# A change to a kernel

A Trainium2 kernel in raw Bass. Each change is traced through the code before it is run; then its result is given, and at the end why.

## The inputs

From the reference program:

~~~python
kernel_name = 'mk_flamingo_gated_d4_seqx_r8_492d82'
~~~

The reference program's inputs, by name, type and shape:

~~~text
x: float32 [4, 512, 128]
ctx_1024: float32 [4, 77, 128]
mask_BxS2_bk0: bool [4, 77]
mask_BxS2_ff1: float32 [4, 77]
mask_Bx1xSxS2_ik1: int32 [4, 1, 512, 77]
g_xattn: float32 [4]
g_ffn: float32 [4]
L0_xattn_ln_x_g: float32 [128]
L0_xattn_ln_x_b: float32 [128]
L0_xattn_ln_l_g: float32 [128]
L0_xattn_ln_l_b: float32 [128]
L0_xattn_q_gamma: float32 [64]
L0_xattn_k_gamma: float32 [64]
L0_xattn_W_q: float32 [128, 128]
L0_xattn_W_kv: float32 [128, 256]
L0_xattn_W_out: float32 [128, 128]
L0_xattn_b_out: float32 [128]
L0_ffn_Wg: float32 [128, 8]
L0_ffn_bg: float32 [8]
L0_ffn_W0: float32 [8, 128, 512]
L0_ffn_b0: float32 [8, 512]
L0_ffn_W1: float32 [8, 128, 512]
L0_ffn_b1: float32 [8, 512]
L0_ffn_W2: float32 [8, 512, 128]
L0_ffn_b2: float32 [8, 128]
L1_xattn_Wq: float32 [128, 128]
L1_xattn_bq: float32 [128]
L1_xattn_Wk: float32 [128, 128]
L1_xattn_bk: float32 [128]
L1_xattn_Wv: float32 [128, 128]
L1_xattn_bv: float32 [128]
L1_xattn_Wo: float32 [128, 128]
L1_xattn_bo: float32 [128]
L1_ffn_router_w: float32 [128, 8]
L1_ffn_router_b: float32 [8]
L1_ffn_w1: float32 [8, 128, 512]
L1_ffn_b1: float32 [8, 512]
L1_ffn_w2: float32 [8, 512, 128]
L1_ffn_b2: float32 [8, 128]
L2_xattn_Wq: float32 [128, 128]
L2_xattn_bq: float32 [128]
L2_xattn_Wk: float32 [128, 128]
L2_xattn_bk: float32 [128]
L2_xattn_Wv: float32 [128, 128]
L2_xattn_bv: float32 [128]
L2_xattn_Wp: float32 [128, 128]
L2_xattn_bp: float32 [128]
L2_ffn_W_fc: float32 [512, 128]
L2_ffn_ln_w: float32 [512]
L2_ffn_ln_b: float32 [512]
L2_ffn_W_proj: float32 [128, 512]
L3_xattn_Wq: float32 [128, 128]
L3_xattn_bq: float32 [128]
L3_xattn_Wk: float32 [128, 128]
L3_xattn_bk: float32 [128]
L3_xattn_Wv: float32 [128, 128]
L3_xattn_bv: float32 [128]
L3_xattn_Wo: float32 [128, 128]
L3_xattn_bo: float32 [128]
L3_ffn_w_gate: float32 [352, 128]
L3_ffn_w_up: float32 [352, 128]
L3_ffn_w_down: float32 [128, 352]
~~~

## The kernel

This version passes the check below. Parts that the changes do not touch are left out, as marked.

~~~python
from contextlib import ExitStack
import numpy as np
import concourse.bass as bass
from concourse import mybir
F32 = mybir.dt.float32
U32 = mybir.dt.uint32
I32 = mybir.dt.int32
U8 = mybir.dt.uint8
BF16 = mybir.dt.bfloat16
ALU = mybir.AluOpType
ACT = mybir.ActivationFunctionType
AX = mybir.AxisListType
B, S, D = 4, 512, 128
CTX = 77
P = 128
TB = S // P
NT = B * TB
T = B * S
H0, DH0 = 2, 64
H, DH = 16, 8
# ... lines 21 to 25 left out
ROWS = H * CTX
RC = -(-ROWS // P)
HALF = H // 2
# ... lines 29 to 59 left out
def flamingo_kernel(nc, x_in, ctx_in, mask0_in, mask3_in, cols_in, rows_in, mats_in, hmask_in, vmask_in, wr_in,
                    e0_w0_in, e0_w1_in, e0_w2_in, e0_b0_in, e0_b1_in, e0_b2_in, e1_w1_in, e1_w2_in, e1_b2_in,
                    ids_in, fc_in, proj_in, gu_in, down_in, xs_rows, ys_rows, xn_rows, y_rows, out):
    with ExitStack() as ctx:
        def sb(name, shape, dt=F32):
# ... lines 65 to 67 left out
        ps = ctx.enter_context(nc.psum_tensor("ps", [P, 8, 512], F32))
# ... lines 69 to 99 left out
        bias1_f = bias1[:, :, :, :].rearrange("p b j k -> p b (j k)")
        cap3 = sb("cap3", [P, NT, CTX])
        resc = sb("resc", [P, 5, D])
        tg = sb("tg", [P, 8])
        tgs = sb("tgs", [P, 1])
# ... lines 105 to 140 left out
        before = sb("before", [P, TB + 1, E])
# ... lines 142 to 168 left out
        sc_sb = wb[:, 0:6, :].rearrange("p a b -> p (a b)")[:, 0:2 * ROWS].rearrange("p (t r) -> p t r", t=2)
        rT = wc[:, 0:5, :, :].rearrange("p a b c -> p (a b c)").rearrange("p (t c q) -> p t c q", t=2, c=RC)
        qT = sb("qT", [P, S])
        mx = sb("mx", [P, 2, H])
        rden = sb("rden", [P, H])
        osb = sb("osb", [P, TB, D])
        oT = sb("oT", [P, S])
# ... lines 176 to 194 left out
        def mat(name):
            return mats[:, MAT[name], :]
        ident = mat("ident")
        def bank(k, n=512, p=P):
            return ps[0:p, k, 0:n]
# ... lines 200 to 206 left out
        xn_ready, xT_ready, xnT_ready = sem("xn_ready"), sem("xT_ready"), sem("xnT_ready")
# ... lines 208 to 211 left out
        a0 = {n: sem("a0_" + n) for n in ["qkv", "qkvc", "ss", "rs", "qkn", "qkT", "qkTc", "s", "mx", "p", "pT",
# ... lines 213 to 219 left out
        att = [None] + [{n: sem(f"att{l}_" + n) for n in ["q", "qc", "s", "sb", "mx", "sub", "t", "p", "pv", "on",
# ... lines 221 to 229 left out
        def wait(eng, s, value):
            if isinstance(value, int) and value <= 0:
                return
            eng.wait_ge(s, value)
# ... lines 234 to 271 left out
        def after(s, b, last):
            return (s, b + 1) if not last else (s + 1, 0)
# ... lines 274 to 321 left out
        def _(pool):
            steps = Steps(pool, pool_step)
            def power(n, ready, done, count, at=0):
                wait(pool, ready, count)
                pool.tensor_tensor(rstd[:, at:at + n], ve[:, at:at + n], mhalf[:, at:at + n], ALU.pow)\
                    .then_inc(done, 1)
            def build_kbd(l, b):
                pool.tensor_tensor(kbd_h[:, bass.ds(b * H, H), :],
                                   kT[:, l - 1, b, :].unsqueeze(1).to_broadcast([P, H, CTX]),
                                   hmask[:, :].unsqueeze(2).to_broadcast([P, H, CTX]), ALU.mult)\
# ... lines 332 to 339 left out
            for b in range(B):
                ins = pool.tensor_copy(kbd_h[:, b * H:b * H + H, :],
                                       ctxT[:, b, :].unsqueeze(1).to_broadcast([P, H, CTX]))
# ... lines 343 to 352 left out
            def stage0(b, last):
                ln(*after(0, b, last))
# ... lines 355 to 358 left out
            def plain(s):
                over_batches(pool, steps, lambda b, last: ln(*after(s, b, last)))
            def attention(s, l):
                a = att[l]
                def shift(b, i):
                    if l == 2:
                        return
                    for hf in range(2):
                        pool.wait_ge(a["mx"], b * 2 * TB + (2 * i + hf + 1))
                        v = sc_sb[:, i % 2, hf * HALF * CTX:(hf + 1) * HALF * CTX].rearrange("p (h k) -> p h k", h=HALF)
                        m = mx[:, i % 2, hf * HALF:(hf + 1) * HALF]
# ... lines 370 to 387 stand in the diff
                else:
                    over_batches(pool, steps, body)
            pool.wait_ge(x1["zero"], 48)
            ln(1, 1)
            for b in range(B):
                if b + 2 < B:
                    ln(1, b + 2)
                pool.wait_ge(x0["at"], b + 1)
                for i in range(TB * b, TB * b + TB):
                    for k in range(TOP):
                        at = bass.IndirectOffsetOnAxis(ap=xs_at[:, i, k:k + 1], axis=0)
# ... lines 399 to 401 left out
            for j in range(NS):
                if j >= RING:
                    pool.wait_ge(x0["tx"], j - RING + 1)
                at = bass.IndirectOffsetOnAxis(ap=tile_at[:, j:j + 1], axis=0)
# ... lines 406 to 408 left out
            def back(b):
                wait(pool, x0["back"], b * (TB * TOP * 16))
                for i in range(b * TB, b * TB + TB):
                    for k in range(TOP):
                        at = bass.IndirectOffsetOnAxis(ap=ys_at[:, i, k:k + 1], axis=0)
                        pool.indirect_dma_start(y_back[:, i, k, :], None, ys_rows[:, :], at)\
                            .then_inc(x0["back"], 16)
            back(0)
# ... lines 417 to 421 left out
            def fetch(e):
                pool.wait_ge(x1["ix"], e + 1)
                wait(pool, x1["T"], e - 1)
                for j in range(SLOT_TILES):
                    at = bass.IndirectOffsetOnAxis(ap=slot_row[:, e, j:j + 1], axis=0)
# ... lines 427 to 430 left out
            for e in range(E):
# ... lines 432 to 434 left out
                wait(pool, x1["added"], e * SLOT_TILES * 16)
                for j in range(SLOT_TILES):
                    at = bass.IndirectOffsetOnAxis(ap=slot_row[:, e, j:j + 1], axis=0)
# ... lines 438 to 443 left out
            def stage5(b, last):
                hidden(b, 1)
                ln(*after(5, b, last))
# ... lines 447 to 456 left out
        def _(pe):
            def transpose_xn(s, b):
                pe.wait_ge(xn_ready, b + (s * B + 1))
                k = b + s * B
                if not (isinstance(k, int) and k == 0):
                    pe.wait_ge(xnT_ready, k)
                for i in range(TB):
                    src = xn0[:, bass.ds(b * TB + i, 1), :].rearrange("p a d -> p (a d)") if s == 1 else xn[:, i, :]
                    ins = pe.transpose(ps[:, 7, i * P:(i + 1) * P], src, ident)
                ins.then_inc(xT_ready, 1)
# ... lines 467 to 494 left out
            for b in range(B):
# ... lines 496 to 500 left out
                for c in range(RC):
                    h0 = FIRST_HEAD[c]
                    ins = pe.matmul(ps[:, 2 * b + c // 7, c % 7 * 72:c % 7 * 72 + 72],
                                    kbd[:, b * ROWS + c * P:b * ROWS + (c + 1) * P],
                                    mats[:, MAT["wv1"]:MAT["wv3"] + 1:4, h0 * DH:(h0 + WIN) * DH],
# ... lines 506 to 508 left out
            for b in range(B):
                ins = pe.transpose(ps[:, 0, b * CTX:(b + 1) * CTX], qkn[0:CTX, b, 0, :], ident[0:CTX, 0:CTX])
# ... lines 511 to 514 left out
            def att0(b, last):
                a = a0
                pe.wait_ge(a["qkn"], b + 1)
                for t in range(2):
                    for i in range(TB):
                        ins = pe.transpose(ps[:, 4 + t, i * P:(i + 1) * P], qkn[:, i, t, :], ident)
                    ins.then_inc(a["qkT"], 1)
                pe.wait_ge(a["qkTc"], b * 2 + 2)
                def scores(u):
                    i, h = u // 2, u % 2
                    if u >= 2:
                        pe.wait_ge(a["p"], b * 8 + (u - 1))
                    q = qT0[:, i * P:(i + 1) * P]
                    pe.matmul(ps[:, 2 * h, 512 - CTX:512], q,
                              kc0[:, h, bass.ds(b, 1), :].rearrange("p a k -> p (a k)"), start=True, stop=True)
                    pe.matmul(ps[:, 2 * h + 1, :], q, kT0[:, h, :], start=True, stop=True)\
                        .then_inc(a["s"], 1)
                def turn(u):
                    h = u % 2
                    pe.wait_ge(a["p"], b * 8 + (u + 1))
                    if u >= 1:
                        pe.wait_ge(a["pTv"], b * 8 + u)
                        pe.wait_ge(a["pTa"], b * 8 + u)
                    for c in range(TB):
                        pe.transpose(ps[:, 4, c * P:(c + 1) * P], p0[:, h, CTX + c * P:CTX + (c + 1) * P], ident)
                    pe.transpose(ps[0:CTX, 5, 0:P], p0[:, h, 0:CTX], ident).then_inc(a["pT"], 1)
                def values(u):
                    i, h = u // 2, u % 2
                    pe.wait_ge(a["pTv"], b * 8 + (u + 1))
                    pe.wait_ge(a["pTa"], b * 8 + (u + 1))
                    o = ps[:, 6, i * P + h * DH0:i * P + (h + 1) * DH0]
                    for c in range(TB):
                        pe.matmul(o, pT0[:, h, c, :],
                                  v0[:, bass.ds(b * TB + c, 1), h * DH0:(h + 1) * DH0].rearrange("p a d -> p (a d)"),
                                  start=(c == 0), stop=False)
                    pe.matmul(o, pT0[0:CTX, h, TB, :],
                              vc0[:, bass.ds(b, 1), h * DH0:(h + 1) * DH0].rearrange("p a d -> p (a d)"),
                              start=False, stop=True).then_inc(a["pv"], 1)
                scores(0)
                scores(1)
                for u in range(8):
                    turn(u)
                    if u + 2 < 8:
                        scores(u + 2)
                    if u == 3:
                        transpose_xn(*after(0, b, last))
                    if u >= 4 and not last:
                        if u == 4:
                            pe.wait_ge(xnT_ready, b + 2)
                        else:
# ... lines 565 to 580 stand in the diff
            pe.wait_ge(pre_act, 6)
            transpose_xn(0, 0)
            pe.wait_ge(xnT_ready, 1)
            for i in range(TB):
                qkv0(0, i, i)
            over(att0)
            def logits(m, b):
                for i in range(TB):
                    ins = pe.matmul(ps[:, 6, i * E:(i + 1) * E], xnT[:, i * P:(i + 1) * P], wr[:, m * E:(m + 1) * E],
                                    start=True, stop=True)
                ins.then_inc(router["logits"], 1)
            def route0(b, last):
                pe.wait_ge(xnT_ready, b + (B + 1))
# ... lines 594 to 597 left out
                pe.matmul(ps[:, 5, 0:TB * E], mat("lower"), gts[:, 0:TB * E], start=True, stop=False)
                pe.matmul(ps[:, 5, 0:TB * E], mat("ones"), before[:, 0:TB, :].rearrange("p i e -> p (i e)"),
# ... lines 600 to 604 left out
            pe.matmul(ps[:, 5, 0:E], mat("ones"), before[:, TB, :], start=True, stop=True).then_inc(x0["cnt"], 1)
            def turn_x(base, k):
                pe.wait_ge(x0_got[k % RING], base * (16 // RING) + (k // RING + 1) * 16)
                pe.transpose(ps[:, 5, 0:P], xt[:, k % RING, :], ident).then_inc(x0["tx"], 1)
            def up0(base, k):
                e = pe.value_load(tile_e[0:1, bass.ds(base + k, 1)], min_val=0, max_val=E - 1)
                pe.wait_ge(x0["txc"], base + (k + 1))
                pe.matmul(bank(k % 2), xtT[:, k % 2, :], wa[:, bass.ds(e, 1), :].rearrange("p a n -> p (a n)"),
                          start=True, stop=True)
                pe.matmul(bank(2 + k % 2), xtT[:, k % 2, :], wb[:, bass.ds(e, 1), :].rearrange("p a n -> p (a n)"),
                          start=True, stop=True).then_inc(x0["h"], 1)
            def turn_h(base, k):
                pe.wait_ge(x0["hm"], base + (k + 1))
                wait(pe, x0["htc"], base + k)
                for c in range(HC):
                    ins = pe.transpose(ps[:, 4, c * P:(c + 1) * P], hg[:, k % 2, c * P:(c + 1) * P], ident)
                ins.then_inc(x0["ht"], 1)
            def down0(base, k, more=None, last=False):
                e = pe.value_load(tile_e[0:1, bass.ds(base + k, 1)], min_val=0, max_val=E - 1)
                if last:
                    pe.wait_ge(x0["htc"], base + (k + 1))
                wait(pe, x0["ye"], base + (k - 1))
                if more is not None:
                    more(6 + k % 2)
                for c in range(HC):
                    ins = pe.matmul(ps[:, 6 + k % 2, 0:P], hmT[k % 2][:, c * P:(c + 1) * P],
                                    wc[:, bass.ds(e, 1), c, :].rearrange("p a d -> p (a d)"), start=(c == 0),
                                    stop=(c == HC - 1))
                ins.then_inc(x0["y"], 1)
            def magnitudes(k):
                pe.wait_ge(lw_dve, 1)
                pe.matmul(ps[:, k, P:P + 2], mat("ones"), small[:, 0, 0:2], start=True, stop=True)
            def ln_row(k):
                pe.wait_ge(lw_dve, 2)
                for c in range(HC):
                    pe.matmul(ps[:, k, 2 * P:3 * P], osb[:, c, :], projq[:, c, :], start=(c == 0), stop=(c == HC - 1))
# ... lines 641 to 662 left out
            for t in range(2):
                for c in range(3):
                    ins = pe.transpose(ps[:, 5 + t, c * P:(c + 1) * P],
                                       raw[:, 2 * HID + (3 * t + c) * D:2 * HID + (3 * t + c + 1) * D], ident)
            for c, (o, n) in enumerate(C3):
                ins = pe.transpose(ps[0:n, 4, c * P:(c + 1) * P], raw_down[:, o:o + n], ident)
# ... lines 669 to 671 left out
            def attention(s, l):
                a = att[l]
                def queries(b):
                    pe.wait_ge(xnT_ready, b + (s * B + 1))
                    pe.matmul(bank(7), mat(f"wq{l}"), xnT[:, :], start=True, stop=True).then_inc(a["q"], 1)
                def scores(b, i):
                    if i == 0:
                        pe.wait_ge(a["qc"], b + 1)
                        pe.wait_ge(kbd_ready, b + ((l - 1) * B + 1))
                    for hf in range(2):
                        u = 2 * i + hf
                        wait(pe, a["sb"], b * 8 + (u - 1))
                        for j in range(2):
                            ins = pe.matmul(ps[:, 2 * hf + j, 0:4 * CTX], qT[:, i * P:(i + 1) * P],
                                            kbd_h[:, bass.ds(b * H + (HALF * hf + 4 * j), 4), :]
                                            .rearrange("p h k -> p (h k)"), start=True, stop=True)
                        ins.then_inc(a["s"], 1)
                def turn(b, i):
# ... lines 690 to 699 stand in the diff
                                               sc_sb[:, i % 2, c * P:c * P + r], ident)
# ... lines 701 to 708 stand in the diff
                                        vaug_w[0:r, l - 1, bass.ds(b, 1), c * VW:(c + 1) * VW]
                                        .rearrange("p a w -> p (a w)"),
# ... lines 711 to 732 stand in the diff
                pe.wait_ge(xnT_ready, b + (3 * B + 1))
                logits(1, b)
                if not last:
                    transpose_xn(3, b + 1)
                pe.wait_ge(router["shifted"], b + (B + 1))
            over(route1)
            with pe.Fori(0, BITS // 2) as k:
                pe.wait_ge(tk_cnt, k + 1)
                pe.matmul(ps[:, 0, 0:3 * E], mat("ones"), small[:, 2, 0:3 * E], start=True, stop=True)\
                    .then_inc(tk_tot, 1)
            pe.wait_ge(tk_cnt, BITS // 2 + 1)
            pe.matmul(ps[:, 0, 0:E], mat("ones"), small[:, 2, 0:E], start=True, stop=True).then_inc(tk_tot, 1)
            def ranks(k, chosen):
                pe.matmul(ps[:, k, 0:NT * E], mat("lower"), chosen(0, NT * E), start=True, stop=False,
                          skip_group_check=True)
                for t in range(1, NT):
                    ins = pe.matmul(ps[:, k, t * E:NT * E], mat("ones"), chosen(0, (NT - t) * E), start=False,
# ... lines 750 to 761 left out
            def up1(e):
                pe.wait_ge(x1["Tc"], e + 1)
                wait(pe, x1["hr"], e - 1)
# ... lines 765 to 768 left out
            def down1(e):
                pe.wait_ge(x1["hr"], e + 1)
                wait(pe, x1["ys"], e - 1)
                for j in range(SLOT_TILES):
                    o = ps[:, 4 + e % 2, j * D:(j + 1) * D]
                    pe.matmul(o, mat("ones")[0:1, :], b2_row[:, e * D:(e + 1) * D], start=True, stop=False)
# ... lines 775 to 783 left out
            for e in range(E):
                pe.wait_ge(x1_got[e % 2], (e // 2 + 1) * SLOT_TILES * 16)
                wait(pe, x1["Tc"], e)
                for j in range(SLOT_TILES):
                    ins = pe.transpose(ps[:, 7, j * P:(j + 1) * P], xg[:, e * SLOT_TILES + j, :], ident)
# ... lines 789 to 798 left out
            def up2(b, i):
                if i == 0:
                    pe.wait_ge(xnT_ready, b + (5 * B + 1))
                wait(pe, f2["g"], b * TB + (i - 1))
# ... lines 803 to 828 left out
            def up3(b, i):
                if i == 0:
                    pe.wait_ge(xnT_ready, b + (7 * B + 1))
                wait(pe, f3["u"], b * TB + (i - 1))
# ... lines 833 to 859 left out
        def _(act):
# ... lines 861 to 868 left out
            def copy_xT(s, b):
                act.wait_ge(xT_ready, b + (s * B + 1))
                if s == 0:
                    act.activation(xnT[:, :], bank(7), ACT.Identity, bias=col("lnl_b"), scale=col("lnl_g"))\
                        .then_inc(xnT_ready, 1)
                else:
                    act.activation(xnT[:, :], bank(7), ACT.Copy).then_inc(xnT_ready, 1)
            def over(main):
                over_batches(act, None, main)
            act.wait_ge(ld_small, 8 * 16)
            act.activation(tg[:, :], row("g"), ACT.Tanh).then_inc(pre_act, 1)
            act.wait_ge(pre_pe, 1)
            act.activation(ctxT[:, :, :].rearrange("p b k -> p (b k)"), bank(1, B * CTX), ACT.Copy)\
                .then_inc(pre_act, 1)
            act.wait_ge(pre_pe, 3)
            act.activation(xnT[:, 0:B * CTX], bank(0, B * CTX), ACT.Identity, bias=col("lnx_b"), scale=col("lnx_g"))\
                .then_inc(pre_act, 1)
            act.wait_ge(pre_pe, 4)
            for l in (1, 2, 3):
                ins = act.activation(kT[:, l - 1, :, :].rearrange("p b k -> p (b k)"), bank(2 + l, B * CTX),
# ... lines 889 to 891 left out
            for b in range(B):
                v = ps[0:CTX, 6 + b // 2, b % 2 * 2 * D:(b % 2 + 1) * 2 * D]
                act.activation(qk[0:CTX, b, 0, :], v[:, 0:D], ACT.Copy)
                ins = act.activation(vc0[:, b, :], v[:, D:2 * D], ACT.Copy)
# ... lines 896 to 898 left out
            for h in range(H0):
                ins = act.activation(kc0[:, h, :, :].rearrange("p b k -> p (b k)"), bank(0, B * CTX), ACT.Copy,
                                     scale=kgam[:, 1 + h:2 + h])
            ins.then_inc(pre_act, 1)
            def copy_qkv(b, i, k):
                act.wait_ge(a0["qkv"], b * TB + (i + 1))
                act.activation(qk[:, i, :, :].rearrange("p a d -> p (a d)"), ps[:, k, 0:2 * D], ACT.Copy)
                act.activation(v0[:, bass.ds(b * TB + i, 1), :].rearrange("p a d -> p (a d)"), ps[:, k, 2 * D:3 * D],
                               ACT.Copy).then_inc(a0["qkvc"], 1)
            def att0(b, last):
                a = a0
                act.wait_ge(a["qkT"], b * 2 + 1)
                act.activation(qT0[:, :], bank(4), ACT.Copy).then_inc(a["qkTc"], 1)
                act.wait_ge(a["qkT"], b * 2 + 2)
                for h in range(H0):
                    ins = act.activation(kT0[:, h, :], bank(5), ACT.Copy, scale=kgam[:, 1 + h:2 + h])
                ins.then_inc(a["qkTc"], 1)
                def copy_ctx(u):
                    act.wait_ge(a["pT"], b * 8 + (u + 1))
                    if u >= 2:
                        act.wait_ge(a["pv"], b * 8 + (u - 1))
                    act.activation(pT0[0:CTX, u % 2, TB, :], ps[0:CTX, 5, 0:P], ACT.Copy).then_inc(a["pTa"], 1)
                for u in range(8):
                    act.wait_ge(a["mx"], b * 8 + (u + 1))
                    if u >= 2:
                        act.wait_ge(a["pT"], b * 8 + (u - 1))
                    s2 = ps[:, 2 * (u % 2):2 * (u % 2) + 2, :].rearrange("p a n -> p (a n)")[:, 512 - CTX:1024]
                    act.activation(p0[:, u % 2, :], s2, ACT.Exp, bias=nmax0[:, u:u + 1],
                                   accum_out=sum0[:, u:u + 1]).then_inc(a["p"], 1)
                    if u >= 1:
                        copy_ctx(u - 1)
                    if u == 4:
                        copy_xT(*after(0, b, last))
                    if u >= 5 and not last:
                        copy_qkv(b + 1, u - 5, 7)
# ... lines 934 to 943 stand in the diff
            over(att0)
            def route0(b, last):
                if not last:
                    copy_xT(1, b + 1)
                act.wait_ge(router["shifted"], b + 1)
                act.activation(small[:, 4, 0:TB], small[:, 3, 0:TB], ACT.Exp).then_inc(router["exp"], 1)
            over(route0)
            def copy_x(base, k):
                act.wait_ge(x0["tx"], base + (k + 1))
                act.activation(xtT[:, k % 2, :], ps[:, 5, 0:P], ACT.Copy).then_inc(x0["txc"], 1)
            def tile(base, k):
# ... lines 955 to 957 left out
                act.activation(hmT[k % 2][:, :], bank(4), ACT.Copy).then_inc(x0["htc"], 1)
# ... lines 959 to 964 left out
            for t in range(2):
                act.activation(guT[:, t, :], ps[:, 5 + t, 0:I3], ACT.Copy)
            for c, (o, n) in enumerate(C3):
                ins = act.activation(downT[0:n, c, :], ps[0:n, 4, c * P:(c + 1) * P], ACT.Copy)
            ins.then_inc(lw_act, 1)
            copy_xT(2, 0)
            def attention(s, l):
                a = att[l]
                scale = DH ** -0.5 if l == 3 else 1.0
                def queries(b):
# ... lines 975 to 982 stand in the diff
                        if g < 2:
                            ins = act.activation(rT[:, i % 2, 4 * g:4 * g + 4, :].rearrange("p c q -> p (c q)"),
                                                 bank(4 + n % 2), ACT.Exp, scale=scale)
                        else:
                            for c in (8, 9):
                                r = CHUNK_ROWS[c]
                                ins = act.activation(rT[0:r, i % 2, c, :], ps[0:r, 4 + n % 2, (c - 8) * P:(c - 7) * P],
# ... lines 990 to 1004 stand in the diff
                if not last:
                    copy_xT(3, b + 1)
                act.wait_ge(router["shifted"], b + (B + 1))
                act.activation(small[:, 4, 0:TB * E], small[:, 3, 0:TB * E], ACT.Exp).then_inc(router["exp"], 1)
            over(route1)
            for e in range(E):
                act.wait_ge(x1["T"], e + 1)
                wait(act, x1["h"], e - 1)
                act.activation(xgT[:, e % 2, :], bank(7, CAP), ACT.Copy).then_inc(x1["Tc"], 1)
                act.wait_ge(x1["h"], e + 1)
                wait(act, x1["y"], e - 1)
# ... lines 1016 to 1022 left out
            def gelu(b, i):
                act.wait_ge(f2["h"], b * TB + (i + 1))
                wait(act, f2["T"], b * TB + (i - 1))
                act.activation(gact[:, i % 2, :], bank(i % 2), ACT.Gelu).then_inc(f2["g"], 1)
            def ffn2(b, last):
                for i in range(TB):
# ... lines 1029 to 1031 left out
                    act.activation(hg[:, i % 2, :], bank(2 + i % 2), ACT.Copy).then_inc(f2["Tc"], 1)
                    if i + 2 < TB:
                        gelu(b, i + 2)
                    elif not last:
                        gelu(b + 1, i + 2 - TB)
                    if i == 1:
                        copy_xT(*after(5, b, last))
# ... lines 1039 to 1042 left out
            def tanh(b, i):
                act.wait_ge(f3["h"], b * TB + (i + 1))
                wait(act, f3["u"], b * TB + (i - 1))
                act.activation(th[:, i % 2, :], ps[:, 2 * (i % 2), 0:I3], ACT.Tanh, scale=0.5).then_inc(f3["t"], 1)
            def ffn3(b, last):
                for i in range(TB):
# ... lines 1049 to 1051 left out
                    act.activation(gact[:, i % 2, 0:2 * P], ps[:, 4 + i % 2, 0:2 * P], ACT.Copy)
                    n = C3[2][1]
                    act.activation(gact[0:n, i % 2, 2 * P:3 * P], ps[0:n, 4 + i % 2, 2 * P:3 * P], ACT.Copy)\
# ... lines 1055 to 1057 left out
                    elif not last:
# ... lines 1059 to 1065 left out
        def _(dve):
            steps = Steps(dve, dve_step)
            V = dve
            def stats(src, n_tiles, p=P, at=0):
                for i in range(n_tiles):
                    ins = V.bn_stats(st[0:p, i, :], src(i))
# ... lines 1072 to 1096 left out
            def ln_b(s, b):
                k = b + s * B
                V.wait_ge(ln_rstd, k + 1)
                wait(V, xT_ready, k)
                if s == 3:
                    wait(V, x1["rows"], b * 16)
                for i in range(TB):
                    dst = xn0[:, bass.ds(b * TB + i, 1), :].rearrange("p a d -> p (a d)") if s == 1 else xn[:, i, :]
# ... lines 1105 to 1122 left out
            def residual(b, y, gate, l):
                steps(V.scalar_tensor_tensor(out=xb(b), in0=y.rearrange("p (i d) -> p i d", i=TB), scalar=gate,
                                             in1=xb(b), op0=ALU.mult, op1=ALU.add))
                if l is not None:
                    steps(V.tensor_tensor(xb(b), xb(b), resc[:, l:l + 1, :].to_broadcast([P, TB, D]), ALU.add))
# ... lines 1128 to 1182 left out
            for b in range(B):
                V.wait_ge(pre_pe, 6 + b)
                for l in (1, 2, 3):
                    for c0, c1 in ((0, 7), (7, RC)):
                        n = c1 - c0
                        src = ps[:, 2 * b + c0 // 7, 0:n * 72].rearrange("p (c l w) -> p c l w", c=n, l=3)[:, :, l - 1, :]
# ... lines 1189 to 1206 left out
            def att0(b, last):
                a = a0
                def copy_p(u):
                    V.wait_ge(a["pT"], b * 8 + (u + 1))
                    if u >= 2:
                        V.wait_ge(a["pv"], b * 8 + (u - 1))
                    V.tensor_copy(pT0[:, u % 2, 0:TB, :].rearrange("p c q -> p (c q)"), bank(4)).then_inc(a["pTv"], 1)
                for u in range(8):
# ... lines 1215 to 1219 left out
                    V.tensor_reduce(nmax0[:, u:u + 1], s2, AX.X, ALU.max, negate=True).then_inc(a["mx"], 1)
# ... lines 1221 to 1231 left out
                V.wait_ge(a["pv"], b * 8 + 8)
                steps(V.reciprocal(rsum0[:, :], sum0[:, :]))
                V.tensor_tensor(osb[:, :, :].rearrange("p i (h d) -> p (i h) d", h=H0),
                                bank(6).rearrange("p (n d) -> p n d", d=DH0),
                                rsum0[:, :].unsqueeze(2).to_broadcast([P, TB * H0, DH0]), ALU.mult).then_inc(a["on"], 1)
# ... lines 1237 to 1255 left out
            def route0(b):
# ... lines 1257 to 1281 left out
                V.sem_inc(x0["sel"], 1)
# ... lines 1283 to 1302 left out
                V.sem_inc(x0["at"], 1)
# ... lines 1304 to 1308 left out
            V.sem_inc(x0["sel"], 1)
# ... lines 1310 to 1344 left out
            V.sem_inc(x0["meta"], 1)
# ... lines 1346 to 1357 left out
            def evacuate(base, k, e, more=None):
                V.wait_ge(x0["y"], base + (k + 1))
                wait(V, x0_yst[k % 2], base * 8 + k // 2 * 16)
                if more is not None:
                    more(6 + k % 2)
                V.tensor_tensor(yt[:, k % 2, :], ps[:, 6 + k % 2, 0:P],
                                b2r[:, bass.ds(e, 1), :].rearrange("p a d -> p (a d)"), ALU.add)\
                    .then_inc(x0["ye"], 1)
            w_raw = raw[:, 0:2 * HID].rearrange("p (t n) -> p t n", t=2)
            def late_magnitudes(k):
                steps(V.tensor_scalar(small[:, 1, 0:2], ps[:, k, P:P + 2], 1.0 / (D * HID), 1e-6, ALU.mult, ALU.add))
                steps(V.reciprocal(small[:, 2, 0:2], small[:, 1, 0:2]))
            def late_row(k):
                steps(V.tensor_scalar(resc[:, 4, :], ps[:, k, 2 * P:3 * P], tg[:, 6:7], None, ALU.mult))
            def late_weights(j):
                if j == 12:
                    V.wait_ge(ld_late, 64)
                    V.tensor_reduce(small[:, 0, 0:2], w_raw, AX.X, ALU.add, apply_absolute_value=True)\
                        .then_inc(lw_dve, 1)
                if j in (24, 25):
                    t = j - 24
                    dst = fcq[:, :] if t == 0 else projq[:, :, :].rearrange("p c d -> p (c d)")
                    V.tensor_scalar(dst, w_raw[:, t, :], small[:, 2, t:t + 1], 0.5, ALU.mult, ALU.is_gt)
                    steps(V.tensor_scalar(w_raw[:, t, :], w_raw[:, t, :], small[:, 2, t:t + 1], -0.5, ALU.mult,
                                          ALU.is_lt))
                    steps(V.tensor_tensor(dst, dst, w_raw[:, t, :], ALU.subtract))
                if j == 25:
                    for c in range(HC):
                        V.tensor_scalar(projw[:, c, :], projq[:, c, :], col("ln_w", c), None, ALU.mult)
                        ins = V.tensor_scalar(osb[:, c, :], mat("ones"), col("ln_b", c), None, ALU.mult)
# ... lines 1388 to 1395 left out
                if j == 37:
                    V.sem_inc(lw_dve, 1)
            def tile0(base, k):
# ... lines 1399 to 1405 left out
                V.tensor_tensor(gact[:, k % 2, :], bank(2 + k % 2), b1r[:, bass.ds(e, 1), :]
                                .rearrange("p a n -> p (a n)"), ALU.add).then_inc(x0["ub"], 1)
                steps(V.tensor_tensor(hg[:, k % 2, :], bank(k % 2), b0r[:, bass.ds(e, 1), :]
# ... lines 1409 to 1418 left out
            def add_back(b):
                V.wait_ge(x0["back"], b * (TB * TOP * 16) + TB * TOP * 16)
                y = y_back[:, bass.ds(b * TB, TB), :, :]
                for k in range(TOP):
                    ins = V.tensor_tensor(y[:, :, k, :], y[:, :, k, :], pick_w[:, bass.ds(b * TB, TB), k:k + 1]
                                          .to_broadcast([P, TB, D]), ALU.mult)
                steps(ins)
                steps(V.tensor_tensor(y[:, :, 0, :], y[:, :, 0, :], y[:, :, 1, :], ALU.add))
                steps(V.scalar_tensor_tensor(out=xb(b), in0=y[:, :, 0, :], scalar=tg[:, 4:5], in1=xb(b),
                                             op0=ALU.mult, op1=ALU.add))
            add_back(0)
            ln_a(2, 0)
# ... lines 1431 to 1498 stand in the diff
                if not last:
                    ln_a(3, b + 1)
                lg = logits(1, b)
                steps(V.tensor_reduce(small[:, 2, 0:TB], lg, AX.X, ALU.max))
                V.tensor_tensor(small[:, 3, 0:TB * E].rearrange("p (i e) -> p i e", e=E), lg,
                                small[:, 2, 0:TB].unsqueeze(2).to_broadcast([P, TB, E]), ALU.subtract)\
                    .then_inc(router["shifted"], 1)
                if not last:
                    ln_b(3, b + 1)
                V.wait_ge(router["exp"], b + (B + 1))
                ex = small[:, 4, 0:TB * E].rearrange("p (i e) -> p i e", e=E)
                steps(V.tensor_reduce(small[:, 5, 0:TB], ex, AX.X, ALU.add))
                steps(V.reciprocal(small[:, 6, 0:TB], small[:, 5, 0:TB]))
                steps(V.tensor_tensor(sc1[:, bass.ds(b * TB, TB), :], ex,
                                      small[:, 6, 0:TB].unsqueeze(2).to_broadcast([P, TB, E]), ALU.mult))
# ... lines 1514 to 1521 left out
            with V.Fori(0, BITS // 2) as k:
                steps.restart()
                steps(V.tensor_tensor(tries, best.to_broadcast([P, 3, E]), bits, ALU.bitwise_or))
                for n in range(3):
                    ins = V.tensor_tensor(reach[:, n, :, :], sc_e,
                                          tries[:, n, :].bitcast(F32).unsqueeze(2).to_broadcast([P, E, NT]),
                                          ALU.is_ge)
                steps(ins)
                V.tensor_reduce(small[:, 2, 0:3 * E].rearrange("p (k e) -> p k e", e=E), reach, AX.X, ALU.add)\
# ... lines 1531 to 1533 left out
                steps(V.tensor_scalar(enough, bank(0, 3 * E).rearrange("p (k e) -> p k e", e=E), float(CAP), None,
# ... lines 1535 to 1540 left out
            cut = best[:, 0, :].bitcast(F32).unsqueeze(1).to_broadcast([P, NT, E])
            V.tensor_tensor(above, sc1[:, :, :], cut, ALU.is_gt)
            steps(V.tensor_tensor(equal, sc1[:, :, :], cut, ALU.is_equal))
            V.tensor_reduce(small[:, 2, 0:E], gts[:, :].rearrange("p (t e) -> p e t", e=E), AX.X, ALU.add)\
                .then_inc(tk_cnt, 1)
            V.tensor_copy(iota_s[:, :], rows[:, ROW["slots"][0]:ROW["slots"][0] + CAP])
            V.tensor_copy(known[:, :, :, 0:2], ids[:, :, :].unsqueeze(2).to_broadcast([P, NT, E, 2]))
            steps(V.tensor_copy(known[:, :, :, 2], sc1[:, :, :]))
            steps(V.tensor_tensor(slot[:, :, :], sc1[:, :, :], known[:, :, :, 2], ALU.subtract))
            steps(V.tensor_copy(known[:, :, :, 3], slot[:, :, :]))
            steps(V.tensor_tensor(known[:, :, :, 4], slot[:, :, :], known[:, :, :, 3], ALU.subtract))
            V.wait_ge(tk_tot, BITS // 2 + 1)
            steps(V.tensor_scalar(small[:, 3, 0:E], bank(0, E), -1.0, float(CAP), ALU.mult, ALU.add))
            V.wait_ge(tk_rank, 1)
            chosen = wsel[:, :, :]
            steps(V.tensor_tensor(chosen, bank(1, NT * E).rearrange("p (t e) -> p t e", e=E),
                                  small[:, 3, 0:E].unsqueeze(1).to_broadcast([P, NT, E]), ALU.is_lt))
# ... lines 1558 to 1562 left out
            steps(V.tensor_tensor(slot[:, :, :], slot[:, :, :], bank(2, NT * E).rearrange("p (t e) -> p t e", e=E),
                                  ALU.add))
            def onehots(e):
                wait(V, x1["iv"], e - 1)
# ... lines 1567 to 1578 left out
            for e in range(E):
# ... lines 1580 to 1587 left out
                V.sem_inc(x1["ix"], 1)
# ... lines 1589 to 1627 left out
            def ffn3(b, last):
# ... lines 1629 to 1646 left out
                V.sem_inc(out_ready, 1)
            over(ffn3)
def constants():
    ident = np.eye(P, dtype=np.float32)
# ... lines 1651 to 1658 left out
def lay_out(a):
    ident, ones, lower, hmask, vmask = constants()
# ... lines 1661 to 1717 left out
~~~

## The check

Each version is built for the chip and then run in the instruction-level simulator with its race detector on. The run must end, and the outputs must be finite and agree with the reference within bounds. A version can fail by a data race, a semaphore race, a deadlock, NaN or inf, wrong values, a read of memory that it has not written, or a refusal by the build. The simulator fills memory that was never written with NaN and refuses most reads of bytes that still belong to an earlier tile. The race detector takes semaphore waits and drains, with what follows from them, as order. Queue order serves between TensorE's matmuls and transposes, except in the row-tile case below; on another engine it does not order a compute instruction's write after an earlier compute instruction's read, whatever the distance. It also counts as data races, when nothing orders them, two engines on one PSUM bank and 32-partition quadrant, reads included; two matmuls from different row tiles of one tiling mode into one bank and quadrant; and two Pool instructions in which different Q7 cores both read or both write the same 16 partitions, the cores being counted from each operand's start partition. A wait on an engine's compute instruction covers its earlier compute instructions. Most reads of SBUF or PSUM bytes last written under another tensor's name are refused, padding included.

## Change 1, to the kernel above

~~~diff
--- before.py
+++ after.py
@@ -370,18 +370,23 @@
                         pool.tensor_tensor(v, v, m.unsqueeze(2).to_broadcast([P, HALF, CTX]), ALU.subtract)\
                             .then_inc(a["sub"], 1)
                 def body(b, last):
-                    if s == 2 and not last:
-                        back(b + 1)
-                    shift(b, 1)
                     ln(*after(s, b, last))
-                    shift(b, 2)
                     shift(b, 3)
+                    if s == 2 and b + 2 < B:
+                        back(b + 2)
                     if not last:
                         shift(b + 1, 0)
                     if l < 3:
                         pool.wait_ge(a["s"], b * 2 * TB + 2 * TB)
                         build_kbd(l + 1, b)
+                    if not last:
+                        shift(b + 1, 1)
+                        shift(b + 1, 2)
                 shift(0, 0)
+                if s == 2:
+                    back(1)
+                shift(0, 1)
+                shift(0, 2)
                 if s == 2:
                     for b in range(B):
                         body(b, b == B - 1)
@@ -565,16 +570,17 @@
                             pe.wait_ge(a["qkvc"], b * TB + (TB + u - 4))
                         qkv0(b + 1, u - 4, 7)
                     values(u)
-                project(b, a, 0)
-            def project(b, a, l):
-                n_on = 1 if l == 0 else TB
+                turn_o(b, a, 4, 1)
+                project(b, a, 0, 5)
+            def turn_o(b, a, k, n_on):
                 pe.wait_ge(a["on"], b * n_on + n_on)
                 for i in range(TB):
-                    ins = pe.transpose(ps[:, 4, i * P:(i + 1) * P], osb[:, i, :], ident)
+                    ins = pe.transpose(ps[:, k, i * P:(i + 1) * P], osb[:, i, :], ident)
                 ins.then_inc(a["oT"], 1)
+            def project(b, a, l, k):
                 pe.wait_ge(a["oTc"], b + 1)
                 for i in range(TB):
-                    ins = pe.matmul(ps[:, 5, i * P:(i + 1) * P], oT[:, i * P:(i + 1) * P], mat(f"wo{l}"),
+                    ins = pe.matmul(ps[:, k, i * P:(i + 1) * P], oT[:, i * P:(i + 1) * P], mat(f"wo{l}"),
                                     start=True, stop=True)
                 ins.then_inc(a["y"], 1)
             pe.wait_ge(pre_dve, 8)
@@ -690,10 +696,7 @@
                     pe.wait_ge(a["sub"], b * 8 + (2 * i + 2))
                     for g in range(3):
                         n = 3 * i + g
-                        if n >= 2:
-                            pe.wait_ge(a["p"], b * 12 + (n - 1))
-                        if n == 1:
-                            pe.wait_ge(a["x"], b + 1)
+                        wait(pe, a["p"], b * 12 + (n - 1))
                         for c in range(4 * g, min(4 * g + 4, RC)):
                             r = CHUNK_ROWS[c]
                             ins = pe.transpose(ps[0:r, 4 + n % 2, (c % 4) * P:(c % 4 + 1) * P],
@@ -701,8 +704,7 @@
                         ins.then_inc(a["t"], 1)
                 def values(b, i):
                     pe.wait_ge(a["p"], b * 12 + (3 * i + 3))
-                    if i >= 1:
-                        pe.wait_ge(a["on"], b * TB + i)
+                    wait(pe, a["on"], b * TB + i)
                     for c in range(RC):
                         r, h0 = CHUNK_ROWS[c], FIRST_HEAD[c]
                         ins = pe.matmul(ps[:, 6, h0 * (DH + 1):(h0 + WIN) * (DH + 1)], rT[0:r, i % 2, c, :],
@@ -711,22 +713,36 @@
                                         start=(c == 0), stop=(c == RC - 1), skip_group_check=True)
                     ins.then_inc(a["pv"], 1)
                 def main(b, last):
-                    for i in range(TB):
-                        if i + 1 < TB:
-                            scores(b, i + 1)
-                        elif not last:
-                            scores(b + 1, 0)
-                        turn(b, i)
-                        if i >= 1:
-                            values(b, i - 1)
-                        if i == 1:
-                            transpose_xn(*after(s, b, last))
-                        if i == 2 and not last:
-                            queries(b + 1)
-                    values(b, TB - 1)
-                    project(b, a, l)
+                    values(b, 0)
+                    scores(b, 3)
+                    turn(b, 2)
+                    pe.wait_ge(a["x"], b + 1)
+                    transpose_xn(*after(s, b, last))
+                    values(b, 1)
+                    if not last:
+                        queries(b + 1)
+                    turn(b, 3)
+                    if not last:
+                        scores(b + 1, 0)
+                    values(b, 2)
+                    if not last:
+                        scores(b + 1, 1)
+                        turn(b + 1, 0)
+                    values(b, 3)
+                    if not last:
+                        scores(b + 1, 2)
+                    else:
+                        pe.wait_ge(xnT_ready, s * B + (B + 1))
+                    turn_o(b, a, 7, TB)
+                    if not last:
+                        turn(b + 1, 1)
+                    project(b, a, l, 7)
                 queries(0)
                 scores(0, 0)
+                scores(0, 1)
+                turn(0, 0)
+                scores(0, 2)
+                turn(0, 1)
                 over(main)
             attention(2, 1)
             def route1(b, last):
@@ -934,10 +950,10 @@
                 copy_ctx(7)
                 if not last:
                     copy_qkv(b + 1, TB - 1, 7)
-                copy_oT(b, a)
-            def copy_oT(b, a):
+                copy_oT(b, a, 4)
+            def copy_oT(b, a, k):
                 act.wait_ge(a["oT"], b + 1)
-                act.activation(oT[:, :], bank(4), ACT.Copy).then_inc(a["oTc"], 1)
+                act.activation(oT[:, :], bank(k), ACT.Copy).then_inc(a["oTc"], 1)
             copy_xT(0, 0)
             for i in range(TB):
                 copy_qkv(0, i, i)
@@ -975,8 +991,7 @@
                     act.wait_ge(a["q"], b + 1)
                     act.activation(qT[:, :], bank(7), ACT.Identity, bias=col(f"bq{l}")).then_inc(a["qc"], 1)
                 def exps(b, i):
-                    if i >= 2:
-                        act.wait_ge(a["pv"], b * TB + (i - 1))
+                    wait(act, a["pv"], b * TB + (i - 1))
                     for g in range(3):
                         n = 3 * i + g
                         act.wait_ge(a["t"], b * 12 + (n + 1))
@@ -990,15 +1005,19 @@
                                                      ACT.Exp, scale=scale)
                         ins.then_inc(a["p"], 1)
                 def main(b, last):
-                    exps(b, 0)
-                    exps(b, 1)
                     copy_xT(*after(s, b, last))
                     exps(b, 2)
                     if not last:
                         queries(b + 1)
                     exps(b, 3)
-                    copy_oT(b, a)
+                    if not last:
+                        exps(b + 1, 0)
+                    copy_oT(b, a, 7)
+                    if not last:
+                        exps(b + 1, 1)
                 queries(0)
+                exps(0, 0)
+                exps(0, 1)
                 over(main)
             attention(2, 1)
             def route1(b, last):
@@ -1431,68 +1450,67 @@
             ln_b(2, 0)
             def attention(s, l):
                 a = att[l]
+                def shift(b, i):
+                    for hf in range(2):
+                        u = 2 * i + hf
+                        V.wait_ge(a["s"], b * 8 + (u + 1))
+                        wait(V, a["t"], b * 12 + (3 * i - 3))
+                        src = ps[:, 2 * hf:2 * hf + 2, 0:4 * CTX]
+                        dst = sc_sb[:, i % 2, hf * HALF * CTX:(hf + 1) * HALF * CTX]
+                        m = mx[:, i % 2, hf * HALF:(hf + 1) * HALF]
+                        if l == 2:
+                            steps(V.tensor_reduce(m, src.rearrange("p j (h k) -> p j h k", h=4), AX.X, ALU.max))
+                            V.tensor_tensor(dst.rearrange("p (j h k) -> p j h k", j=2, h=4),
+                                            src.rearrange("p j (h k) -> p j h k", h=4),
+                                            m.rearrange("p (j h) -> p j h", j=2).unsqueeze(3)
+                                            .to_broadcast([P, 2, 4, CTX]), ALU.subtract).then_inc(a["sub"], 1)
+                            V.wait_ge(a["sub"], b * 8 + (u + 1))
+                            V.sem_inc(a["sb"], 1)
+                            continue
+                        if l == 1:
+                            ins = V.scalar_tensor_tensor(
+                                out=dst.rearrange("p (j n) -> p j n", j=2), in0=src, scalar=DH ** -0.5,
+                                in1=bias1_f[:, bass.ds(b, 1), :].to_broadcast([P, 2, 4 * CTX]),
+                                op0=ALU.mult, op1=ALU.add)
+                        else:
+                            ins = V.tensor_tensor(
+                                dst.rearrange("p (h k) -> p h k", h=HALF).rearrange("p (j h) k -> p j h k", j=2),
+                                src.rearrange("p j (h k) -> p j h k", h=4),
+                                cap3[:, bass.ds(b * TB + i, 1), :].unsqueeze(1).to_broadcast([P, 2, 4, CTX]),
+                                ALU.min)
+                        ins.then_inc(a["sb"], 1)
+                        V.wait_ge(a["sb"], b * 8 + (u + 1))
+                        V.tensor_reduce(m, dst.rearrange("p (h k) -> p h k", h=HALF), AX.X, ALU.max)\
+                            .then_inc(a["mx"], 1)
+                def norm(b, i):
+                    V.wait_ge(a["pv"], b * TB + (i + 1))
+                    o = ps[:, 6, 0:H * (DH + 1)].rearrange("p (h w) -> p h w", h=H)
+                    steps(V.reciprocal(rden[:, :], o[:, :, DH]))
+                    V.tensor_tensor(osb[:, i, :].rearrange("p (h d) -> p h d", h=H), o[:, :, 0:DH],
+                                    rden[:, :].unsqueeze(2).to_broadcast([P, H, DH]), ALU.mult)\
+                        .then_inc(a["on"], 1)
                 def main(b, last):
-                    def shift(b, i):
-                        for hf in range(2):
-                            u = 2 * i + hf
-                            V.wait_ge(a["s"], b * 8 + (u + 1))
-                            if i != 1:
-                                wait(V, a["t"], b * 12 + (3 * i - 3))
-                            src = ps[:, 2 * hf:2 * hf + 2, 0:4 * CTX]
-                            dst = sc_sb[:, i % 2, hf * HALF * CTX:(hf + 1) * HALF * CTX]
-                            m = mx[:, i % 2, hf * HALF:(hf + 1) * HALF]
-                            if l == 2:
-                                steps(V.tensor_reduce(m, src.rearrange("p j (h k) -> p j h k", h=4), AX.X, ALU.max))
-                                V.tensor_tensor(dst.rearrange("p (j h k) -> p j h k", j=2, h=4),
-                                                src.rearrange("p j (h k) -> p j h k", h=4),
-                                                m.rearrange("p (j h) -> p j h", j=2).unsqueeze(3)
-                                                .to_broadcast([P, 2, 4, CTX]), ALU.subtract).then_inc(a["sub"], 1)
-                                V.wait_ge(a["sub"], b * 8 + (u + 1))
-                                V.sem_inc(a["sb"], 1)
-                                continue
-                            if l == 1:
-                                ins = V.scalar_tensor_tensor(
-                                    out=dst.rearrange("p (j n) -> p j n", j=2), in0=src, scalar=DH ** -0.5,
-                                    in1=bias1_f[:, bass.ds(b, 1), :].to_broadcast([P, 2, 4 * CTX]),
-                                    op0=ALU.mult, op1=ALU.add)
-                            else:
-                                ins = V.tensor_tensor(
-                                    dst.rearrange("p (h k) -> p h k", h=HALF).rearrange("p (j h) k -> p j h k", j=2),
-                                    src.rearrange("p j (h k) -> p j h k", h=4),
-                                    cap3[:, bass.ds(b * TB + i, 1), :].unsqueeze(1).to_broadcast([P, 2, 4, CTX]),
-                                    ALU.min)
-                            ins.then_inc(a["sb"], 1)
-                            V.wait_ge(a["sb"], b * 8 + (u + 1))
-                            V.tensor_reduce(m, dst.rearrange("p (h k) -> p h k", h=HALF), AX.X, ALU.max)\
-                                .then_inc(a["mx"], 1)
-                    def norm(i):
-                        V.wait_ge(a["pv"], b * TB + (i + 1))
-                        o = ps[:, 6, 0:H * (DH + 1)].rearrange("p (h w) -> p h w", h=H)
-                        steps(V.reciprocal(rden[:, :], o[:, :, DH]))
-                        V.tensor_tensor(osb[:, i, :].rearrange("p (h d) -> p h d", h=H), o[:, :, 0:DH],
-                                        rden[:, :].unsqueeze(2).to_broadcast([P, H, DH]), ALU.mult)\
-                            .then_inc(a["on"], 1)
-                    if last is None:
-                        shift(b, 0)
-                        return
-                    shift(b, 1)
                     if s == 2 and not last:
                         add_back(b + 1)
                     ln_a(*after(s, b, last))
-                    shift(b, 2)
+                    norm(b, 0)
                     ln_b(*after(s, b, last))
-                    norm(0)
                     shift(b, 3)
-                    norm(1)
+                    norm(b, 1)
                     if not last:
                         shift(b + 1, 0)
-                    norm(2)
-                    norm(3)
+                    norm(b, 2)
+                    if not last:
+                        shift(b + 1, 1)
+                    norm(b, 3)
+                    if not last:
+                        shift(b + 1, 2)
                     V.wait_ge(a["y"], b + 1)
-                    residual(b, bank(5), tgs[:, 0:1] if l == 2 else tg[:, l:l + 1], l)
+                    residual(b, bank(7), tgs[:, 0:1] if l == 2 else tg[:, l:l + 1], l)
                     V.sem_inc(a["x"], 1)
                 V.sem_inc(a["x"], 1)
-                main(0, None)
+                for i in range(3):
+                    shift(0, i)
                 over(main)
             attention(2, 1)
             def route1(b, last):
~~~

### Trace

**Step 1. The hunks in order.**
- Pool: `body` is reordered. `shift(0, 1)`, `shift(0, 2)` and `back(1)` move ahead of the loop, `back(b + 2)` replaces `back(b + 1)`, and `shift(b + 1, 1)` and `shift(b + 1, 2)` end the body. It touches `sc_sb`, `mx`, `y_back`, `a["sub"]` and `x0["back"]`.
- PE `project` is split into `turn_o(b, a, k, n_on)` and `project(b, a, l, k)`. Stage 0 keeps banks 4 and 5, and later stages use bank 7.
- PE `turn`: the `n >= 2` guard and the `a["x"]` wait go, leaving `wait(pe, a["p"], b * 12 + (n - 1))`.
- PE `values`: the `a["on"]` wait becomes unconditional.
- PE `main` becomes a software pipeline, with a prologue up to `turn(0, 1)`.
- ACT `copy_oT` takes the bank. `exps` waits on `a["pv"]` across batches. `main` starts with `copy_xT`, and `exps(0, 0)` and `exps(0, 1)` move ahead of the loop.
- DVE: `shift` and `norm` move out of `main`, three shifts run before it, and the residual reads bank 7.

**Step 2. Pool `back`.** Does `back(2)`, issued one batch earlier, blur the count that `add_back(1)` waits on? `back(b)` first does `wait(pool, x0["back"], b * (TB * TOP * 16))`, so with TB·TOP·16 = X the third group is issued only after 2X has arrived. `add_back(1)` waits for exactly 2X, which only groups 0 and 1 can supply. The declaration of `y_back` is left out, so any aliasing there cannot be judged.

**Step 3. Score banks and `sc_sb`.** `scores(b, i)` writes banks 0 to 3 after `wait(pe, a["sb"], b * 8 + (u - 1))`. For `scores(0, 2)`, u = 4 needs 3, which is the shift with u = 2 on the same banks. `shift(b, i)` rewrites slot `i % 2` after `a["t"]` ≥ 12b + 3i − 3. For (0, 2) that is 3, the end of `turn(0, 0)`, and for (1, 0) it is 9, the end of `turn(0, 2)`. Both match the tile two earlier.

**Step 4. Bank 7.** `transpose_xn` overwrites it after `a["x"]` ≥ b + 1, and the previous residual raises that. `turn_o` overwrites the query result. When not last, `scores(b + 1, 0)` has already waited for `a["qc"]` ≥ b + 2, so ACT has finished its read. When last, `pe.wait_ge(xnT_ready, s * B + (B + 1))` covers the ACT copy for the next stage. `project` waits for `oTc`, and the residual waits for `y`. In route1, `transpose_xn(3, 1)` waits for `xn_ready` from `ln_b(3, 1)`, which DVE issues after the residual. That order holds.

**Step 5. Prologue of attention(2, 1).** PE runs `queries(0)`, `scores(0, 0)`, `scores(0, 1)`, `turn(0, 0)`, `scores(0, 2)`, `turn(0, 1)`.
- `turn(0, 0)` has n = 0, 1, 2. The waits on `a["p"]` are −1 and 0 (both skipped) and 1.
- `turn(0, 1)` has n = 3, 4, 5. The waits are 2, 3 and 4.

ACT issues `exps(0, 0)` and `exps(0, 1)` right after `queries(0)`. Each group waits for `a["t"]` ≥ n + 1 and then increments `a["p"]`. So n = 2 on PE needs exp group 0, whose transposes are already done, and n = 5 needs exp group 3, whose transposes (n = 3) are also done. The `pv` waits for i = 0 and 1 are −1 and 0 and are skipped. After the prologue `a["p"]` reaches 6 and cannot go higher until ACT enters `main`.

The dropped `a["x"]` wait protected bank 5 from readers of the earlier stage. `turn(0, 0)` now relies on `a["sub"]` ≥ 2, which follows DVE's shift(0, 0), and ACT's older reads precede `qc`. The order still stands.

**Step 6. PE `main(0)` against ACT `main(0)`.** Can the first trip advance?

PE: `values(0, 0)` needs `a["p"]` ≥ 3, which holds. `scores(0, 3)` needs `a["sb"]` ≥ 5 and 6, from DVE's prologue `shift(0, 2)`, which needs `a["s"]` 5 and 6 and `a["t"]` ≥ 3. These hold too. Next comes `turn(0, 2)`, which needs `a["sub"]` ≥ 6 from Pool's prologue shift(0, 2). Its groups are:
- g = 0, n = 6: needs `a["p"]` ≥ 5, met; bank 4.
- g = 1, n = 7: needs 6, met; bank 5.
- g = 2, n = 8: needs 7, because bank 4 still holds group 6.

The seventh increment is `exps(0, 2)` with g = 0. On ACT the new `main` reads:

`copy_xT(*after(s, b, last))`
`exps(b, 2)`

So `copy_xT(2, 1)` comes first, with `act.wait_ge(xT_ready, b + (s * B + 1))`, which is 1 + 2·4 + 1 = 10. The increment that takes `xT_ready` to 10 is `ins.then_inc(xT_ready, 1)` in `transpose_xn(2, 1)`. PE issues that call after `turn(b, 2)`:

`turn(b, 2)`
`pe.wait_ge(a["x"], b + 1)`
`transpose_xn(*after(s, b, last))`

PE therefore waits for group 6's exp, ACT waits for a transpose that PE has not reached, and neither stream can skip its wait.

**Step 7. Can anything break this cycle?** Could `xT_ready` already be 10? Calls are counted as b + s·B, and the earlier ones end at (2, 0), count 9. `transpose_xn` itself waits for `xnT_ready` equal to its index, so it cannot have run ahead. Could `a["p"]` reach 7 elsewhere? The only increment on it is in `exps`, once per group, and its calls for batch 0 are (0, 0) and (0, 1) before `main`. PE's reordering pulls only weight loads ahead, and the Trainium skill states that matmuls start and complete in program order. The replaced order had `transpose_xn` at i == 1, before the turn of tile 2, so this cycle is new.

**Step 8. Remaining places.** `exps(b + 1, 0)` needs `values(b, 2)`, and PE places that before `turn(b + 1, 0)`, so the tail of the batch would advance. `norm` and `values` alternate on bank 6 through `a["on"]`. The `qT` rewrite follows `a["q"]`, which comes after `scores(b, 3)` on PE.

**Step 9. Weighing.** The bank and slot checks found no unordered access. The stall of Step 6 needs no special schedule: it occurs at b = 0 of attention(2, 1), with PE at n = 8 and ACT in `copy_xT(2, 1)`. DVE then stops before its `norm(0, 1)` work can be fed, and Pool stops behind it. The run is expected to hang there.

Verdict before the run: it deadlocks (chance of passing: 2 in 100).

### Result

The version deadlocked.

~~~text
DeadlockException: Deadlock detected!
simulate(): machine quiescent with 22 timeline(s) still parked — deadlock:
  core 0 I-155: parked on SemWait { wait: SyncWait { sync_type: semaphore, id: 118, ant_name: Some("xn_ready"), wait_mode: sem_ge_imm, wait_value: Some(13), wait_reg: None }, receive_overhead_ns: 0 }
  core 0 I-3742: parked on SemWait { wait: SyncWait { sync_type: semaphore, id: 180, ant_name: Some("att1_p"), wait_mode: sem_ge_reg, wait_value: None, wait_reg: Some("PE_tmp_3739") }, receive_overhead_ns: 29 }
  core 0 I-584: parked on SemWait { wait: SyncWait { sync_type: semaphore, id: 177, ant_name: Some("att1_mx"), wait_mode: sem_ge_imm, wait_value: Some(9), wait_reg: None }, receive_overhead_ns: 35 }
[cut]
~~~

## Trying a fix

Step 6 found this cycle. The att1_p wait is register-held: PE at n = 8 needs 7, behind ACT's copy_xT(2, 1). Pool's att1_mx 9 is shift(1, 0), starved because DVE stops in norm(0, 1). The xn_ready 13 waiter, stage 3, likely an output queue, is a bystander. The list is cut.

~~~diff
--- before.py
+++ after.py
@@ -1006,6 +1006,6 @@
                         ins.then_inc(a["p"], 1)
                 def main(b, last):
+                    exps(b, 2)
                     copy_xT(*after(s, b, last))
-                    exps(b, 2)
                     if not last:
                         queries(b + 1)
~~~

With exps(b, 2) first, ACT follows PE's order: turn(b, 2), transpose_xn, queries(b + 1), turn(b, 3). The exps need only values(b, 0) and the transposes of tile 2, both ahead on PE. The copy still precedes queries, so bank 7, xnT and qT keep their order. The tail counts also advance. The remaining risk is a race that the deadlock hid, in later stages' left-out lines or an alias of y_back. Chance of passing: 85 in 100.

The patched version passed the check.

The pass confirms the cycle and that nothing behind it fails the check; the patched version was not run on a chip. Swapping two calls cures the fault and adds no wait. It puts `copy_xT` behind all of tile 2's exps; the first of them has to come before it in any case, since PE's new order places `transpose_xn` behind `turn(b, 2)`. Moving the `a["x"]` wait and `transpose_xn` ahead of `turn(b, 2)` on PE is another place, untested. Calling the stage 3 waiter an output queue guessed at left-out lines.

## Why change 1 failed

Two in-order streams must meet their mutual signals in compatible order. Before the change, PE called `transpose_xn` at `i == 1`, ahead of tile 2's turn, so ACT could take the copy first. The rule comes from the code's waits and the Trainium skill's PSUM page, by which ScalarE's queue is strict FIFO and matmuls keep program order. A chip would hang too (not run).

The trace in hindsight. The trace's verdict and the forecast of the try were right. Step 6 decided it, and Step 7 properly excluded any other source of either increment.

One detail in Step 4 is false for the first trip: "the previous residual raises that". At b = 0 of `attention(2, 1)` the value 1 of `a["x"]` comes from the standalone `V.sem_inc(a["x"], 1)` ahead of the loop. Later trips are as stated. Step 5 is too narrow on the dropped `a["x"]` wait: in the replaced order bank 5 also held each batch's projection, so from the second batch on the wait kept `turn` behind the previous batch's residual. The change moves that projection to bank 7, where the `a["x"]` wait before `transpose_xn` takes over the task.

Step 2 left the aliasing of `y_back` open because its declaration is left out. The patched version keeps every hunk of the change outside ACT's `main`, so its pass raises no objection to the orders in Steps 2 to 5 and 8, though no run tested one of those hunks alone.

To carry over. When a loop is software-pipelined across engines and one engine's call moves past another, write out both in-order streams for the first trip, for a middle one with its carry into the next, and for the last. Check that no engine's wait precedes the increment that the other engine needs to reach the matching signal.
